# A change to a kernel

A Trainium2 kernel in raw Bass. Each change is traced through the code before it is run; then its result is given, and at the end why.

## The inputs

The reference program's inputs, by name, type and shape:

~~~text
L0_attn_x: float32 [2, 512, 256]
L0_attn_Wq: float32 [2048, 256]
L0_attn_Wk: float32 [2048, 256]
L0_attn_Wv: float32 [2048, 256]
L0_attn_Wo: float32 [256, 2048]
L0_ffn_router_w: float32 [32, 256]
L0_ffn_gate_w: float32 [32, 96, 256]
L0_ffn_up_w: float32 [32, 96, 256]
L0_ffn_down_w: float32 [32, 256, 96]
L1_attn_w_norm: float32 [256]
L1_attn_W_in: float32 [256, 1024]
L1_attn_conv_w: float32 [4, 512]
L1_attn_conv_b: float32 [512]
L1_attn_W_xp: float32 [512, 160]
L1_attn_W_dt: float32 [128, 512]
L1_attn_b_dt: float32 [512]
L1_attn_A_log: float32 [512, 16]
L1_attn_D: float32 [512]
L1_attn_W_out: float32 [512, 256]
L1_ffn_gate_cp: float32 [2033]
L1_ffn_up_cp: float32 [2033]
L1_ffn_down_cp: float32 [2033]
L2_attn_nu_log: float32 [32]
L2_attn_theta_log: float32 [32]
L2_attn_B_re: float32 [32, 256]
L2_attn_B_im: float32 [32, 256]
L2_attn_C_re: float32 [256, 32]
L2_attn_C_im: float32 [256, 32]
L2_attn_D: float32 [256]
L2_ffn_lut: float32 [16]
L2_ffn_gate_idx: int32 [688, 256]
L2_ffn_up_idx: int32 [688, 256]
L2_ffn_down_idx: int32 [256, 688]
L3_attn_w_q: float32 [256, 2048]
L3_attn_b_q: float32 [2048]
L3_attn_w_k: float32 [256, 2048]
L3_attn_b_k: float32 [2048]
L3_attn_w_v: float32 [256, 2048]
L3_attn_b_v: float32 [2048]
L3_attn_w_o: float32 [2048, 256]
L3_attn_b_o: float32 [256]
L3_ffn_router_scale: float32 [256]
L3_ffn_gate_w: float32 [256, 8]
L3_ffn_gate_up: float32 [8, 256, 512]
L3_ffn_down: float32 [8, 256, 256]
L3_ffn_per_expert_scale: float32 [8]
~~~

## The kernel

This version passes the check below. Parts that the changes do not touch are left out, as marked.

~~~python
from contextlib import ExitStack
import numpy as np
import concourse.bass as bass
from concourse import mybir
FP32 = mybir.dt.float32
FP32R = mybir.dt.float32r
BF16 = mybir.dt.bfloat16
INT32 = mybir.dt.int32
ACT = mybir.ActivationFunctionType
ALU = mybir.AluOpType
AXIS = mybir.AxisListType
P = 128
BATCH, T, D = 2, 512, 256
NT = T // P
# ... lines 15 to 23 left out
CH, NS, RANK, TAPS = 512, 16, 128, 4
KC = CH // P
# ... lines 26 to 38 left out
        self.sem = ctx.enter_context(nc.semaphore(name))
        self.base = 0
    def at(self, n):
        return self.base + n
    def close(self, n):
        self.base = self.base + n
class Chain:
    def __init__(self, eng, count, start=0):
        self.eng, self.count, self.start, self.n = eng, count, start, 0
    def link(self, instruction):
        instruction.then_inc(self.count.sem, 1)
        self.n += 1
    def wait(self):
        self.eng.wait_ge(self.count.sem, self.count.at(self.start + self.n))
    def all(self, instruction):
        self.link(instruction)
        self.wait()
class Machine:
    def __init__(self, nc, ctx, dram):
        self.nc, self.ctx, self.dram = nc, ctx, dram
        self.signals = {}
        sb = lambda name, shape, dt=FP32: ctx.enter_context(nc.sbuf_tensor(name, shape, dt))
# ... lines 61 to 67 left out
        self.ident = sb("ident", [P, P])
# ... lines 69 to 80 left out
    def sig(self, name):
        if name not in self.signals:
            self.signals[name] = Signal(self.nc, self.ctx, name)
        return self.signals[name]
# ... lines 85 to 95 left out
def reciprocal_root(nc, chain, rs):
# ... lines 97 to 99 left out
    chain.all(nc.vector.tensor_scalar(rs[:, 4], rs[:, 4], -0.5, 1.5, ALU.mult, ALU.add))
    chain.all(nc.vector.tensor_tensor(rs[:, 3], rs[:, 2], rs[:, 4], ALU.mult))
def prepare(m):
    nc, dram = m.nc, m.dram
    with ExitStack() as local_ctx:
        sb = m.local(local_ctx)
# ... lines 106 to 115 left out
        constants = [
            (m.ident[:], dram["ident"]), (m.ident_bf[:], dram["ident_bf"]), (m.mask_bf[:], dram["mask_bf"]),
            (m.bo_row[:, 0, :], dram["bo"]), (m.bo_row[:, 1, :], dram["bo"]),
            (lru_in[:], dram["lru_in"]), (lru_sign[:], dram["lru_sign"]), (lru_fold[:], dram["lru_fold"]),
        ]
        with nc.Block() as block:
            @block.sync
            def _(sp):
                for dst, src in constants:
                    sp.dma_start(dst, src).then_inc(loaded.sem, 16)
            @block.scalar
            def _(act):
                act.wait_ge(loaded.sem, loaded.at(16 * len(constants)))
                chain = Chain(act, act_chain)
                chain.all(nc.scalar.activation(lru[:, 0:1], lru_in[:, 0:1], ACT.Abs))
                chain.all(nc.scalar.activation(lru[:, 1:2], lru[:, 0:1], ACT.Exp, scale=-1.0))
                nc.scalar.activation(lru[:, 3:4], lru_in[:, 1:2], ACT.Exp).then_inc(lru_act.sem, 1)
                chain.all(nc.scalar.activation(lru[:, 2:3], lru[:, 1:2], ACT.Ln, bias=1.0))
                act.wait_ge(lru_dve.sem, lru_dve.at(1))
                chain.all(nc.scalar.activation(lru[:, 5:6], lru[:, 4:5], ACT.Identity, bias=lru[:, 2:3]))
                chain.all(nc.scalar.activation(lru[:, 6:7], lru[:, 5:6], ACT.Exp))
                nc.scalar.activation(lru[:, 7:8], lru[:, 6:7], ACT.Exp, scale=-1.0).then_inc(lru_act.sem, 1)
                act.wait_ge(lru_dve.sem, lru_dve.at(2))
                nc.scalar.activation(lru[:, 14:15], lru[:, 12:13], ACT.Sin)
                nc.scalar.activation(lru[:, 15:16], lru[:, 13:14], ACT.Sin).then_inc(lru_act.sem, 1)
                act.wait_ge(lru_dve.sem, lru_dve.at(3))
                nc.scalar.activation(m.lru_gamma[:], lru[:, 17:18], ACT.Sqrt)
                act_chain.close(chain.n)
            @block.vector
            def _(dve):
# ... lines 146 to 157 left out
                chain.all(nc.vector.scalar_tensor_tensor(lru[:, 9:10], lru[:, 8:9], -c1, lru[:, 3:4], ALU.mult, ALU.add))
                chain.all(nc.vector.scalar_tensor_tensor(lru[:, 10:11], lru[:, 8:9], -c2, lru[:, 9:10], ALU.mult, ALU.add))
                chain.all(nc.vector.scalar_tensor_tensor(lru[:, 11:12], lru[:, 8:9], -c3, lru[:, 10:11], ALU.mult, ALU.add))
                fold_turn(nc, chain, lru, 11, 16, 18)
                chain.all(nc.vector.tensor_scalar(lru[:, 19:20], lru[:, 16:17], float(np.pi / 2), None, ALU.add))
# ... lines 163 to 169 left out
                chain.all(nc.vector.tensor_scalar(lru[:, 22:23], lru[:, 21:22], -1.0, 1.0, ALU.mult, ALU.add))
# ... lines 171 to 180 left out
                for c in range(2):
# ... lines 182 to 184 left out
                    chain.all(nc.vector.tensor_tensor(blend[:, 2 + c], blend[:, 0], blend[:, 1], ALU.add))
# ... lines 186 to 192 left out
class SplineRows:
    def __init__(self, m, ctx):
        sb = m.local(ctx)
# ... lines 196 to 203 left out
    def make(self, pool, interlude):
        m, nc = self.m, self.m.nc
        load = lambda n: pool.dma_start(self.coef[:, n % 2], m.dram["spline_coef"][n])\
            .then_inc(self.coef_loaded[n % 2].sem, 16)
        pool.dma_start(self.points[:], m.dram["spline_points"]).then_inc(self.loaded.sem, 16)
# ... lines 209 to 212 left out
        for n in range(8):
            pool.wait_ge(self.coef_loaded[n % 2].sem, self.coef_loaded[n % 2].at(16 * (n // 2 + 1)))
            rows = self.rows[:, n]
            for j in range(WINDOW):
                for w in range(3):
                    out = self.term[:, j % 2, w] if j else rows[:, w]
                    chain.link(nc.gpsimd.tensor_scalar(out, self.coef[:, n % 2, j], self.points[:, n, w, j:j + 1],
                                                       1.0, ALU.mult, ALU.mult))
                chain.wait()
                if j == WINDOW // 2:
                    interlude(2 * n)
                if j:
                    chain.link(nc.gpsimd.tensor_tensor(rows, rows, self.term[:, j % 2], ALU.add))
            chain.wait()
# ... lines 227 to 233 left out
    def turn(self):
        m, nc = self.m, self.m.nc
        turned, stored = m.sig("rows_turned"), m.sig("turned_stored")
        with nc.Block() as block:
            @block.tensor
            def _(pe):
                for n in range(8):
                    if n >= 2:
                        pe.wait_ge(stored.sem, stored.at(n - 1))
                    for w in range(3):
                        for k in range(KD):
                            at = ((w % 2) * 2 + k) * P
                            last = nc.tensor.transpose(m.banks[:, 2 * (n % 2) + w // 2, at:at + P],
                                                       self.rows[:, n, w, k * P:(k + 1) * P], m.ident[:])
                    last.then_inc(turned.sem, 1)
            @block.scalar
            def _(act):
                for n in range(8):
                    act.wait_ge(turned.sem, turned.at(n + 1))
                    half, q = divmod(n, 4)
                    b = 2 * (n % 2)
                    for w in range(2):
                        out = m.spline_gu[:, :, w, half * 512:(half + 1) * 512]
                        out = out.rearrange("p k (c q) -> p k q c", q=4)[:, :, q, :]
                        src = m.banks[:, b, w * 2 * P:(w + 1) * 2 * P].rearrange("p (k c) -> p k c", k=KD)
                        nc.scalar.activation(out, src, ACT.Copy)
                    src = m.banks[:, b + 1, 0:2 * P].rearrange("p (k c) -> p k c", k=KD)
                    nc.scalar.activation(m.spline_down[:, 2 * q:2 * q + 2, half * P:(half + 1) * P], src, ACT.Copy)\
                      .then_inc(stored.sem, 1)
        turned.close(8)
        stored.close(8)
class TableWeights:
    LINKS = 4 + LUT // 2 + 7 + 1
    def __init__(self, m, ctx):
        sb = m.local(ctx)
# ... lines 269 to 273 left out
        self.carrier = sb("carrier", [P, 3])
# ... lines 275 to 277 left out
    def load(self, sp, g, par):
        src = self.m.dram["lut_idx"][bass.ds(g, 1)].rearrange("a p f -> (a p) f")
        sp.dma_start(self.idx[:, par], src).then_inc(self.idx_loaded[par].sem, 16)
    def start(self, sp):
        sp.dma_start(self.table[:], self.m.dram["lut"].broadcast_to([P, LUT])).then_inc(self.loaded.sem, 16)
# ... lines 283 to 286 left out
    def part(self, dve, g, par, pair, quarter):
        nc, chain = self.m.nc, Chain(dve, self.chain, self.LINKS * g)
        carry = lambda n: nc.vector.memset(self.carrier[:, n:n + 1], 0.0)
# ... lines 290 to 292 left out
        if quarter == 0:
            dve.wait_ge(self.idx_loaded[par].sem, self.idx_loaded[par].at(16 * (pair + 1)))
            for b in range(4):
                ins = nc.vector.tensor_scalar(bits[:, b], self.idx[:, par], 1 << b, None, ALU.bitwise_and)
                chain.link(ins)
        if quarter == 1:
            chain.wait()
            dve.sem_inc(self.read.sem, 1)
            for j in range(LUT // 2):
                chain.link(nc.vector.tensor_scalar(tree[:, j], bits[:, 0], self.delta[:, j:j + 1],
                                                   self.table[:, 2 * j:2 * j + 1], ALU.mult, ALU.add))
        if quarter == 2:
            chain.wait()
            carry(0)
            for a in (0, 2, 4, 6):
                chain.link(nc.vector.copy_predicated(tree[:, a], bits[:, 1], tree[:, a + 1]))
        if quarter == 3:
            chain.wait()
            carry(1)
            for a in (0, 4):
                chain.link(nc.vector.copy_predicated(tree[:, a], bits[:, 2], tree[:, a + 2]))
            chain.wait()
            carry(2)
            chain.link(nc.vector.copy_predicated(tree[:, 0], bits[:, 3], tree[:, 4]))
            chain.wait()
            chain.link(nc.vector.tensor_copy(self.m.lut_w[:, bass.ds(g * LUT_CHUNK, LUT_CHUNK)], tree[:, 0]))
    def close(self):
        self.loaded.close(17)
        self.chain.close(GROUPS * self.LINKS)
        self.read.close(GROUPS)
        for s in self.idx_loaded:
            s.close(16 * GROUPS // 2)
def fold_turn(nc, chain, v, src, dst, tmp):
    chain.all(nc.vector.tensor_scalar(v[:, tmp:tmp + 1], v[:, src:src + 1], float(np.pi), -TWO_PI,
                                      ALU.is_gt, ALU.mult))
    chain.all(nc.vector.tensor_tensor(v[:, dst:dst + 1], v[:, src:src + 1], v[:, tmp:tmp + 1], ALU.add))
    chain.all(nc.vector.tensor_scalar(v[:, tmp:tmp + 1], v[:, dst:dst + 1], -float(np.pi), TWO_PI,
                                      ALU.is_lt, ALU.mult))
    chain.all(nc.vector.tensor_tensor(v[:, dst:dst + 1], v[:, dst:dst + 1], v[:, tmp:tmp + 1], ALU.add))
def normalise(m, b, layer):
# ... lines 333 to 336 left out
    with ExitStack() as local_ctx:
        sb = m.local(local_ctx)
        extra = sb("extra", [P, NT, D])
        skip = sb("skip", [P, D])
        with nc.Block() as block:
            @block.sync
            def _(sp):
                if layer == 0:
                    sp.dma_start(m.x[:], m.dram["x"][b].rearrange("(t p) d -> p t d", p=P)).then_inc(loaded.sem, 16)
                if layer == 3:
                    sp.dma_start(skip[:], m.dram["lru_d"].broadcast_to([P, D])).then_inc(loaded.sem, 16)
            @block.vector
            def _(dve):
# ... lines 350 to 352 left out
                if layer:
                    for h in range(2):
                        x_pair = m.x[:, 2 * h:2 * h + 2].rearrange("p t d -> p (t d)")
                        chain.link(nc.vector.tensor_tensor(x_pair, x_pair, m.acc[:, h, :], ALU.add))
                    if layer == 2:
                        chain.wait()
                        chain.link(nc.vector.tensor_tensor(m.x[:], m.x[:], m.xn[:], ALU.add))
                    if layer == 3:
                        chain.link(nc.vector.tensor_tensor(extra[:], m.xn[:],
                                                           skip[:].unsqueeze(1).broadcast_to([P, NT, D]), ALU.mult))
                        chain.wait()
                        chain.link(nc.vector.tensor_tensor(m.x[:], m.x[:], extra[:], ALU.add))
                    chain.wait()
                for t in range(NT):
                    chain.link(nc.vector.bn_stats(m.stats[:, t], m.x[:, t]))
                chain.wait()
                for t in range(NT):
                    chain.link(nc.vector.bn_aggr(m.mv[:, t], m.stats[:, t]))
                chain.wait()
                nc.vector.tensor_scalar(m.rs[:, 0], m.mv[:, :, 1], 1e-5, None, ALU.add).then_inc(stepped.sem, 1)
# ... lines 373 to 384 left out
            @block.scalar
            def _(act):
                act.wait_ge(stepped.sem, stepped.at(1))
                nc.scalar.activation(m.rs[:, 1], m.rs[:, 0], ACT.Sqrt).then_inc(rooted.sem, 1)
                for k in range(KD):
                    act.wait_ge(turned.sem, turned.at(k + 1))
                    nc.scalar.activation(m.xnT[:, k], m.banks[:, k, :], ACT.Copy)
                    nc.scalar.activation(m.xnT_parts[0][:, k], m.banks[:, k, :], ACT.Copy)\
                      .then_inc(high_ready.sem, 1)
            @block.tensor
            def _(pe):
                for k in range(KD):
                    for t in range(NT):
                        pe.wait_ge(normed.sem, normed.at(t + 1))
                        last = nc.tensor.transpose(m.banks[:, k, t * P:(t + 1) * P],
                                                   m.xn[:, t, k * P:(k + 1) * P], m.ident[:])
                    last.then_inc(turned.sem, 1)
# ... lines 402 to 409 left out
def attention(m, layer, spline=None):
    nc = m.nc
    rotary = layer == 0
    heads_dram = m.dram[f"heads{layer}"]
# ... lines 414 to 424 left out
    with ExitStack() as local_ctx:
        sb = m.local(local_ctx)
# ... lines 427 to 446 left out
        bias_of = lambda h, which: biases[:, bass.ds(h, 1), which:which + 1].rearrange("p a n -> p (a n)")
# ... lines 448 to 455 left out
        with nc.Block() as block:
            @block.sync
            def _(sp):
                def load(h, par):
                    sp.dma_start(raw[par][:], head_rows(heads_dram, h)).then_inc(loaded[par].sem, 16)
                load(0, 0)
                if rotary:
                    sp.dma_start(rope_cos[:], m.dram["rope_cos"]).then_inc(rope_loaded.sem, 16)
                    sp.dma_start(rope_sin[:], m.dram["rope_sin"]).then_inc(rope_loaded.sem, 16)
                else:
                    sp.dma_start(biases[:], m.dram["biases3"]).then_inc(rope_loaded.sem, 16)
                load(1, 1)
                with sp.Fori(0, HEADS // 2 - 1) as i:
                    for par in range(2):
                        h = 2 * i + par
                        sp.wait_ge(qkv_split.sem, qkv_split.at(h + 1))
                        sp.wait_ge(wo_split.sem, wo_split.at(h + 1))
                        load(h + 2, par)
            @block.tensor
            def _(pe):
# ... lines 476 to 506 left out
                def turn():
                    for k in range(NT):
                        out = score_tile(3 - k)
                        for i in range(k, NT):
                            last = nc.tensor.transpose(out[:, (i - k) * P:(i - k + 1) * P],
                                                       prob_tile(i)[:, k * P:(k + 1) * P], m.ident[:])
# ... lines 513 to 568 left out
                with pe.Fori(0, HEADS // 2 - 1) as i:
# ... lines 570 to 576 left out
            @block.vector
            def _(dve):
                def spread_qk(h, par, at):
                    if not rotary:
                        for which in range(2):
                            dve.wait_ge(qk_high.sem, qk_high.at(2 * h + which + 1))
                            last = nc.vector.scalar_tensor_tensor(
                                qkT_low[:, which], qk_psum[:, which], bias_of(h, which),
                                qkT[:, which].bitcast(FP32), ALU.add, ALU.subtract)
# ... lines 586 to 594 left out
                    chain.link(nc.vector.tensor_tensor(rot[0:32, 0], qk_psum[32:64], sin(32), ALU.mult))
                    chain.link(nc.vector.tensor_tensor(rot[32:64, 0], qk_psum[0:32], sin(0), ALU.mult))
                    cos = rope_cos[:].unsqueeze(1).broadcast_to([64, 2, T])
                    chain.link(nc.vector.tensor_tensor(rot[:, 1], qk_psum[0:64], cos, ALU.mult))
                    chain.wait()
                    nc.vector.tensor_tensor(qkT[0:64], rot[:, 0], rot[:, 1], ALU.add).then_inc(qk_ready.sem, 1)
                def softmax(h, at):
                    chain = Chain(dve, dve_chain, at)
                    for n, i in enumerate((3, 2, 1, 0)):
                        if n < 3:
                            dve.wait_ge(scored.sem, scored.at(3 * h + n + 1))
                        chain.link(nc.vector.reduce_max(row_max[:, i:i + 1], score_tile(i), AXIS.X))
                    chain.wait()
# ... lines 608 to 615 left out
                def store_low(h):
# ... lines 617 to 626 left out
                    else:
                        last = nc.vector.scalar_tensor_tensor(yT_low[:], v_psum, bias_of(h, 2), yT[:].bitcast(FP32),
                                                              ALU.add, ALU.subtract)
# ... lines 630 to 633 left out
                with dve.Fori(0, HEADS // 2 - 1) as i:
# ... lines 635 to 645 left out
            @block.scalar
            def _(act):
# ... lines 648 to 697 left out
                with act.Fori(0, HEADS // 2 - 1) as i:
# ... lines 699 to 704 left out
            @block.gpsimd
            def _(pool):
                def low(columns, high, split, h, par):
                    pool.wait_ge(high.sem, high.at(h + 1))
                    nc.gpsimd.tensor_tensor(parts[par][1][:, columns], raw[par][:, columns],
                                            parts[par][0][:, columns].bitcast(FP32), ALU.subtract)                      .then_inc(split.sem, 1)
                low_qkv = lambda h, par: low(slice(0, QKV), qkv_high, qkv_split, h, par)
                low_wo = lambda h, par: low(slice(QKV, QKV + D), wo_high, wo_split, h, par)
                def lows(h, par):
                    low_qkv(h + 2, par)
                    low_wo(h + 1, 1 - par)
                low_qkv(0, 0)
                low_wo(0, 0)
                low_qkv(1, 1)
                if spline:
                    spline.make(pool, lambda h: lows(h, h % 2) if h < HEADS - 2 else None)
                else:
                    with pool.Fori(0, HEADS // 2 - 1) as i:
                        for par in range(2):
                            lows(2 * i + par, par)
                low_wo(HEADS - 1, 1)
# ... lines 726 to 742 left out
def head_rows(dram, h):
    return dram[bass.ds(h, 1)].rearrange("a p f -> (a p) f")
# ... lines 745 to 748 left out
def gated_mlp_engines(m, shape, sb, first_bank, gate_up, down, scale_of, split):
# ... lines 750 to 752 left out
    F, R = shape.cols, len(shape.rows)
# ... lines 754 to 789 left out
    def turn(pe, n, par):
        pe.wait_ge(hidden_ready.sem, hidden_ready.at(n + 1))
        for r, rows in enumerate(shape.rows):
            last = nc.tensor.transpose(turned_psum(par)[0:rows, r], hidden[par][:, r * P:r * P + rows], m.ident[:])
        last.then_inc(hidden_turned.sem, 1)
    def add(pe, n, t, par, gpar):
# ... lines 796 to 838 left out
    def close():
        n = NT * shape.groups
        for s in (gate_done, gated, hidden_ready, hidden_turned, hiddenT_ready, added):
            s.close(n)
        if split:
            low_ready.close(n)
    m.store_low = store_low
    return multiply, turn, add, activate, store_turned, gate, close, gate_done, added
def mixture(m, layer, with_table=False):
# ... lines 848 to 850 left out
    F, R = shape.cols, len(shape.rows)
    experts_dram, router_dram = m.dram[f"experts{layer}"], m.dram[f"router{layer}"]
# ... lines 853 to 862 left out
    with ExitStack() as local_ctx:
        sb = m.local(local_ctx)
# ... lines 865 to 878 left out
        scale_of = lambda g, t, e: weight[:, t, bass.ds(g * shape.experts + e, 1)]
        multiply, turn, add, activate, store_turned, gate, close, gate_done, added = gated_mlp_engines(
# ... lines 881 to 886 left out
        with nc.Block() as block:
            @block.sync
            def _(sp):
                def load(g, gpar):
                    sp.dma_start(raw[gpar][:], head_rows(experts_dram, g)).then_inc(experts_loaded[gpar].sem, 16)
                sp.dma_start(router[:], router_dram).then_inc(loaded.sem, 16)
                if layer == 3:
                    sp.dma_start(router_scale[:], m.dram["router_scale"]).then_inc(loaded.sem, 16)
                    sp.dma_start(per_expert[:], m.dram["per_expert"].broadcast_to([P, E])).then_inc(loaded.sem, 16)
                if table:
                    table.start(sp)
                for g in range(2):
                    load(g, g)
                    if table:
                        table.load(sp, g, g)
                with sp.Fori(0, GROUPS // 2 - 1) as i:
                    for gpar in range(2):
                        g = 2 * i + gpar
                        sp.wait_ge(gu_split.sem, gu_split.at(g + 1))
                        sp.wait_ge(down_split.sem, down_split.at(g + 1))
                        load(g + 2, gpar)
                        if table:
                            sp.wait_ge(table.read.sem, table.read.at(g + 1))
                            table.load(sp, g + 2, gpar)
            @block.tensor
            def _(pe):
# ... lines 913 to 921 left out
                def step(n, c, pair):
# ... lines 923 to 929 left out
                    if not (isinstance(n, int) and n == 0):
# ... lines 931 to 933 left out
                        add(pe, n - 1, prev % NT, prev % 2, prev // NT)
# ... lines 935 to 937 left out
                with pe.Fori(0, GROUPS // 2 - 1) as i:
# ... lines 939 to 942 left out
                add(pe, ITEMS - 1, NT - 1, 1, 1)
            @block.vector
            def _(dve):
                chain = Chain(dve, dve_chain)
                chain.link(nc.vector.memset(logits[:, :, E:], -3e38))
                dve.wait_ge(loaded.sem, loaded.at(16 * n_loads))
                if layer == 3:
# ... lines 950 to 954 left out
                    nc.vector.tensor_scalar(m.rs[:, 0], square_sum[:], 1.0 / D, 1e-6, ALU.mult, ALU.add)\
# ... lines 956 to 965 left out
                for t in range(NT):
                    chain.link(nc.vector.max(top[:, t], logits[:, t]))
                chain.wait()
                chain.link(nc.vector.tensor_tensor(expd[:], logits[:, :, 0:E],
                                                   top[:, :, 0:1].broadcast_to([P, NT, E]), ALU.subtract))
                chain.wait()
                chain.all(nc.vector.memset(top[:, :, TOP:], -3e38))
                for t in range(NT):
                    chain.link(nc.vector.match_replace(replaced[:, t], top[:, t], logits[:, t], 3e38))
                chain.wait()
# ... lines 976 to 1002 left out
                with dve.Fori(0, GROUPS // 2 - 1) as i:
# ... lines 1004 to 1008 left out
            @block.scalar
            def _(act):
# ... lines 1011 to 1054 left out
                with act.Fori(0, GROUPS // 2 - 1) as i:
# ... lines 1056 to 1059 left out
            @block.gpsimd
            def _(pool):
                def low(columns, high, split, g, gpar):
                    pool.wait_ge(high.sem, high.at(g + 1))
                    nc.gpsimd.tensor_tensor(parts[gpar][1][:, columns], raw[gpar][:, columns],
                                            parts[gpar][0][:, columns].bitcast(FP32), ALU.subtract)\
                      .then_inc(split.sem, 1)
                low_gu = lambda g, gpar: low(slice(0, GU), gu_high, gu_split, g, gpar)
                low_down = lambda g, gpar: low(slice(GU, GU + R * D), down_high, down_split, g, gpar)
                low_gu(0, 0)
                low_down(0, 0)
                low_gu(1, 1)
                with pool.Fori(0, GROUPS // 2 - 1) as i:
                    low_down(2 * i + 1, 1)
                    low_gu(2 * i + 2, 0)
                    low_down(2 * i + 2, 0)
                    low_gu(2 * i + 3, 1)
                low_down(GROUPS - 1, 1)
# ... lines 1078 to 1092 left out
def state_space(m):
    nc, dram = m.nc, m.dram
    loaded, in_weights = m.sig("ss_loaded"), m.sig("ss_in_loaded")
    square_step, stepped, rooted = m.sig("square_step"), m.sig("ln_var"), m.sig("ln_root")
    scaled, turned, xmT_ready = m.sig("ln_normed"), m.sig("ln_turned"), m.sig("xmT_ready")
    projected, xs_ready, z_ready = m.sig("ss_projected"), m.sig("xs_ready"), m.sig("z_ready")
    conv_ready, u_ready = m.sig("conv_ready"), m.sig("u_ready")
    low_rank, dt_in, bc_split = m.sig("low_rank"), m.sig("dt_in"), m.sig("bc_split")
    spread, b_stored, c_stored = m.sig("bc_spread"), m.sig("b_stored"), m.sig("c_stored")
    dt_done, dt_parts = m.sig("dt_done"), m.sig("dt_parts")
    softplus_step, delta_ready = m.sig("softplus_step"), m.sig("delta_ready")
    decay_ready, scanned, product_ready, summed = (m.sig("decay_ready"), m.sig("scanned"), m.sig("product_ready"),
                                                   m.sig("summed"))
# ... lines 1106 to 1122 stand in the diff
        w_norm, A = sb("w_norm", [P, KD]), sb("A", [P, KC, NS])
# ... lines 1124 to 1132 stand in the diff
            m, shape, sb, 0, lambda g, k: m.spline_gu[:, k, :, bass.ds(g * D, D)],
            lambda g, r: m.spline_down[:, bass.ds(2 * g + r, 1), :].rearrange("p a d -> p (a d)"), None, False)
# ... lines 1135 to 1141 stand in the diff
            @block.sync
            def _(sp):
                sp.dma_start(w_in, dram["w_in"]).then_inc(in_weights.sem, 16)
                for dst, src in loads:
                    sp.dma_start(dst, src).then_inc(loaded.sem, 16)
            @block.tensor
            def _(pe):
                for k in range(KD):
                    for t in range(NT):
                        pe.wait_ge(scaled.sem, scaled.at(t + 1))
                        last = nc.tensor.transpose(m.banks[:, k, t * P:(t + 1) * P], xm[:, t, k * P:(k + 1) * P],
                                                   m.ident[:])
# ... lines 1154 to 1156 left out
                for c in range(2 * KC):
                    if c >= 2:
                        if c - 2 < KC:
                            pe.wait_ge(xs_ready.sem, xs_ready.at(c - 1))
                        else:
                            pe.wait_ge(z_ready.sem, z_ready.at(c - 1 - KC))
                    for k in range(KD):
                        last = nc.tensor.matmul(m.banks[:, 4 + c % 2, :], w_in[:, k, c * P:(c + 1) * P], xmT[:, k],
                                                start=k == 0, stop=k == KD - 1)
                    last.then_inc(projected.sem, 1)
                pe.wait_ge(loaded.sem, loaded.at(16 * len(loads)))
                for k in range(KC):
                    pe.wait_ge(u_ready.sem, u_ready.at(k + 1))
                    nc.tensor.matmul(m.banks[:, 0, :], w_xp[:, k, 0:RANK], u[:, k], start=k == 0, stop=k == KC - 1)
                    last = nc.tensor.matmul(m.banks[0:2 * NS, 1, :], w_xp[:, k, RANK:], u[:, k],
                                            start=k == 0, stop=k == KC - 1)
                last.then_inc(low_rank.sem, 1)
                pe.wait_ge(dt_in.sem, dt_in.at(1))
                pe.wait_ge(z_ready.sem, z_ready.at(KC))
                for c in range(KC):
                    if c >= 2:
                        pe.wait_ge(dt_parts.sem, dt_parts.at(c - 1))
                    nc.tensor.matmul(m.banks[:, 4 + c % 2, :], w_dt[:, c * P:(c + 1) * P], rank_in[:],
                                     start=True, stop=True).then_inc(dt_done.sem, 1)
                pe.wait_ge(bc_split.sem, bc_split.at(1))
                for n in range(NS):
                    for which, stored in ((0, b_stored), (1, c_stored)):
                        if n >= 2:
                            pe.wait_ge(stored.sem, stored.at(n - 1))
                        nc.tensor.matmul(m.banks[:, 2 * which + n % 2, :], select[:, which * NS + n, :], split[:],
                                         start=True, stop=True).then_inc(spread.sem, 1)
                pe.wait_ge(b_stored.sem, b_stored.at(NS))
                pe.wait_ge(c_stored.sem, c_stored.at(NS))
                pe.wait_ge(dt_parts.sem, dt_parts.at(KC))
                pe.sem_inc(summed.sem, PRODUCTS)
                with pe.Fori(0, KC) as c:
                    pe.wait_ge(y_taken.sem, y_taken.at(c + 1))
                    for n in range(NS):
                        pe.wait_ge(product_ready.sem, product_ready.at(NS * c + n + 1))
# ... lines 1196 to 1209 stand in the diff
                        last = nc.tensor.matmul(m.acc_tile(t), yg[:, t * P:(t + 1) * P],
                                                w_out[:, bass.ds(c, 1), :].rearrange("p a d -> p (a d)"),
                                                start=False, stop=False, skip_group_check=True)
                    last.then_inc(joined.sem, 1)
            @block.scalar
            def _(act):
                for t in range(NT):
                    nc.scalar.activation(squares, m.xn[:, t], ACT.Square, accum_out=square_sum[:, t:t + 1])\
                      .then_inc(square_step.sem, 1)
                    act.wait_ge(square_step.sem, square_step.at(t + 1))
                act.wait_ge(stepped.sem, stepped.at(1))
                nc.scalar.activation(m.rs[:, 1], m.rs[:, 0], ACT.Sqrt).then_inc(rooted.sem, 1)
                act.wait_ge(loaded.sem, loaded.at(16 * len(loads)))
                for k in range(KD):
                    act.wait_ge(turned.sem, turned.at(k + 1))
                    nc.scalar.activation(xmT[:, k], m.banks[:, k, :], ACT.Copy, scale=w_norm[:, k:k + 1])\
                      .then_inc(xmT_ready.sem, 1)
                for c in range(KC):
                    act.wait_ge(projected.sem, projected.at(c + 1))
                    nc.scalar.activation(xp[:, c, TAPS - 1:], m.banks[:, 4 + c % 2, :], ACT.Copy)\
                      .then_inc(xs_ready.sem, 1)
                for c in range(KC):
                    act.wait_ge(projected.sem, projected.at(KC + c + 1))
                    nc.scalar.activation(silu_z[:, c], m.banks[:, 4 + c % 2, :], ACT.Silu).then_inc(z_ready.sem, 1)
                for c in range(KC):
# ... lines 1235 to 1237 left out
                nc.scalar.activation(rank_in[:], m.banks[:, 0, :], ACT.Copy).then_inc(dt_in.sem, 1)
                for c in range(KC):
# ... lines 1240 to 1243 left out
                act.wait_ge(dt_parts.sem, dt_parts.at(KC))
                nc.scalar.activation(du, du, ACT.Exp, scale=-1.0).then_inc(softplus_step.sem, 1)
                nc.scalar.activation(A[:], A[:], ACT.Exp).then_inc(softplus_step.sem, 1)
                act.wait_ge(softplus_step.sem, softplus_step.at(2))
                nc.scalar.activation(du, du, ACT.Ln, bias=1.0).then_inc(softplus_step.sem, 1)
                for n in range(NS):
                    act.wait_ge(spread.sem, spread.at(2 * n + 1))
                    nc.scalar.activation(Bs[:, n], m.banks[:, n % 2, :], ACT.Copy).then_inc(b_stored.sem, 1)
                act.wait_ge(delta_ready.sem, delta_ready.at(1))
                with act.Fori(0, KC) as c:
                    for n in range(NS):
                        act.wait_ge(scanned.sem, scanned.at(NS * c + n + 1))
                        nc.scalar.activation(decay[:, n % DECAYS],
# ... lines 1257 to 1269 stand in the diff
                chain = Chain(dve, dve_chain)
                dve.wait_ge(square_step.sem, square_step.at(NT))
                nc.vector.tensor_scalar(m.rs[:, 0], square_sum[:], 1.0 / D, 1e-5, ALU.mult, ALU.add)\
                  .then_inc(stepped.sem, 1)
                dve.wait_ge(stepped.sem, stepped.at(1))
                dve.wait_ge(rooted.sem, rooted.at(1))
                reciprocal_root(nc, chain, m.rs)
                for t in range(NT):
                    nc.vector.tensor_scalar(xm[:, t], m.xn[:, t], m.rs[:, 3, t:t + 1], None, ALU.mult)\
                      .then_inc(scaled.sem, 1)
                dve.wait_ge(loaded.sem, loaded.at(16 * len(loads)))
                chain.all(nc.vector.memset(xp[:, :, 0:TAPS - 1], 0.0))
                conv = delta
                for c in range(KC):
                    dve.wait_ge(xs_ready.sem, xs_ready.at(c + 1))
                    chain.all(nc.vector.tensor_scalar(conv[:, c], xp[:, c, 0:T], vec[:, c, 0:1], vec[:, c, 4:5],
                                                      ALU.mult, ALU.add))
                    for j in range(1, TAPS):
                        last = nc.vector.scalar_tensor_tensor(conv[:, c], xp[:, c, j:j + T], vec[:, c, j:j + 1],
                                                              conv[:, c], ALU.mult, ALU.add)
# ... lines 1290 to 1293 left out
                bc = m.banks[0:2 * NS, 1, :]
                chain.all(nc.vector.tensor_copy(split[0:2 * NS], bc))
                chain.all(nc.vector.tensor_tensor(rest, bc, split[0:2 * NS], ALU.subtract))
                chain.all(nc.vector.tensor_copy(mid[:], rest))
                chain.link(nc.vector.tensor_copy(split[2 * NS:4 * NS], mid[:]))
                chain.link(nc.vector.tensor_tensor(split[4 * NS:6 * NS], rest, mid[:], ALU.subtract))
                chain.wait()
                nc.vector.memset(rest[:, 0:1], 0.0).then_inc(bc_split.sem, 1)
                dve.wait_ge(softplus_step.sem, softplus_step.at(3))
                chain.link(nc.vector.tensor_scalar(A[:], A[:], -1.0, None, ALU.mult))
                chain.all(nc.vector.tensor_tensor(delta[:], delta[:], du, ALU.add))
                chain.all(nc.vector.tensor_tensor(du, delta[:], u[:], ALU.mult))
                nc.vector.memset(rest[:, 0:1], 0.0).then_inc(delta_ready.sem, 1)
                for n in range(NS):
                    dve.wait_ge(spread.sem, spread.at(2 * n + 2))
                    nc.vector.tensor_copy(Cs[:, n], m.banks[:, 2 + n % 2, :]).then_inc(c_stored.sem, 1)
                dve.wait_ge(c_stored.sem, c_stored.at(NS))
                dve.wait_ge(b_stored.sem, b_stored.at(NS))
                dve.sem_inc(scanned.sem, DECAYS)
                dve.sem_inc(y_taken.sem, 1)
                ahead = chain.n
                with dve.Fori(0, KC) as c:
# ... lines 1316 to 1336 stand in the diff
                            nc.vector.scalar_tensor_tensor(hidden[t % 2][:], blended[t % 2][:], 0.5,
# ... lines 1338 to 1348 stand in the diff
                     (z_ready, KC), (conv_ready, KC), (u_ready, KC), (low_rank, 1), (dt_in, 1), (bc_split, 1),
                     (spread, 2 * NS), (b_stored, NS), (c_stored, NS), (dt_done, KC), (dt_parts, KC),
                     (softplus_step, 3), (delta_ready, 1), (decay_ready, KC * NS), (scanned, KC * NS + DECAYS),
                     (product_ready, KC * NS), (summed, KC * NS + PRODUCTS), (y_taken, KC + 1), (gated_y, KC),
                     (joined, KC)):
            s.close(n)
def clear_acc(m, pe):
    for h in range(2):
        m.nc.tensor.matmul(m.acc[:, h, :], m.one_row[:], m.zero_row[:], start=True, stop=False,
                           skip_group_check=True)
def linear_recurrence(m):
    nc, dram = m.nc, m.dram
# ... lines 1361 to 1365 left out
    with ExitStack() as local_ctx:
        sb = m.local(local_ctx)
# ... lines 1368 to 1371 left out
        multiply, turn, add, activate, store_turned, gate, close, gate_done, _ = gated_mlp_engines(
# ... lines 1373 to 1375 left out
        with nc.Block() as block:
            @block.sync
            def _(sp):
                sp.dma_start(w_b[:], dram["lru_b"]).then_inc(loaded.sem, 16)
                sp.dma_start(w_c[:], dram["lru_c"]).then_inc(loaded.sem, 16)
            @block.tensor
            def _(pe):
                clear_acc(m, pe)
                pe.wait_ge(loaded.sem, loaded.at(32))
                for k in range(KD):
                    last = nc.tensor.matmul(lru_psum, w_b[:, k], m.xnT[:, k], start=k == 0, stop=k == KD - 1)
                last.then_inc(projected.sem, 1)
                for s in range(STEPS):
                    pe.wait_ge(h_ready.sem, h_ready.at(s + 1))
                    shift = 1 << s
                    nc.tensor.matmul(lru_psum[:, shift:], m.lru_step[:, s], h[:, 0:T - shift], start=True, stop=True)\
                      .then_inc(stepped.sem, 1)
                pe.wait_ge(h_ready.sem, h_ready.at(STEPS + 1))
                for t in range(NT):
                    nc.tensor.matmul(m.acc_tile(t), h[:, t * P:(t + 1) * P], w_c[:], start=False, stop=False,
                                     skip_group_check=True)
                multiply(0, 0, 0)
                for n in range(ITEMS):
                    if n + 1 < ITEMS:
                        multiply((n + 1) % NT, (n + 1) % 2, (n + 1) // NT)
                    turn(pe, n, n % 2)
                    if n:
                        add(pe, n - 1, (n - 1) % NT, (n - 1) % 2, (n - 1) // NT)
                add(pe, ITEMS - 1, NT - 1, 1, 1)
            @block.vector
            def _(dve):
                dve.wait_ge(loaded.sem, loaded.at(32))
                dve.wait_ge(projected.sem, projected.at(1))
                nc.vector.tensor_scalar(w_c[STATES:], w_c[STATES:], -1.0, None, ALU.mult)
                nc.vector.tensor_scalar(h[:], lru_psum, m.lru_gamma[:], None, ALU.mult).then_inc(h_ready.sem, 1)
                for s in range(STEPS):
                    dve.wait_ge(h_ready.sem, h_ready.at(s + 1))
                    dve.wait_ge(stepped.sem, stepped.at(s + 1))
                    shift = 1 << s
                    nc.vector.tensor_tensor(h[:, shift:], h[:, shift:], lru_psum[:, shift:], ALU.add)\
                      .then_inc(h_ready.sem, 1)
                for n in range(ITEMS):
                    gate(dve, n, None, n % NT, n % 2)
            @block.scalar
            def _(act):
                for n in range(ITEMS):
                    activate(act, n, n % 2)
                    if n:
                        store_turned(act, n - 1, (n - 1) % 2)
                store_turned(act, ITEMS - 1, 1)
# ... lines 1426 to 1429 left out
def finish(m, b, out, add_mixer=True):
    nc = m.nc
    joined, stored = m.sig("sequence_joined"), m.sig("sequence_stored")
    with nc.Block() as block:
        @block.vector
        def _(dve):
            for h in range(2):
                x_pair = m.x[:, 2 * h:2 * h + 2].rearrange("p t d -> p (t d)")
                nc.vector.tensor_tensor(x_pair, x_pair, m.acc[:, h, :], ALU.add).then_inc(joined.sem, 1)
        @block.sync
        def _(sp):
            for h in range(2):
                sp.wait_ge(joined.sem, joined.at(h + 1))
                sp.dma_start(out[b, h * 2 * P:(h + 1) * 2 * P].rearrange("(t p) d -> p t d", p=P),
                             m.x[:, 2 * h:2 * h + 2]).then_inc(stored.sem, 16)
            sp.wait_ge(stored.sem, stored.at(32))
    joined.close(2)
    stored.close(32)
def clear_stage(m):
    with m.nc.Block() as block:
        @block.tensor
        def _(pe):
            clear_acc(m, pe)
STOP = 4
def hybrid_stack_kernel(nc, dram, out):
    with ExitStack() as ctx:
        m = Machine(nc, ctx, dram)
# ... lines 1457 to 1477 left out
def shape_constants():
    f32, bf16 = np.float32, np.dtype("bfloat16")
    out = {"ident": np.eye(P, dtype=f32), "ident_bf": np.eye(P).astype(bf16)}
# ... lines 1481 to 1487 left out
    rows = np.arange(6 * NS)[:, None, None] % (2 * NS) == np.arange(2 * NS)[None, :, None]
    out["select"] = np.broadcast_to(rows, (6 * NS, 2 * NS, P)).astype(bf16)
# ... lines 1490 to 1493 left out
    base, frac, at = spline_grid()
# ... lines 1495 to 1510 left out
    at = i - 1 - base[:, None]
# ... lines 1512 to 1518 left out
def laid_out(v):
# ... lines 1520 to 1548 left out
    out["w_xp"] = by_rows(v["L1_attn_W_xp"])
    out["w_dt"] = v["L1_attn_W_dt"]
    out["w_out"] = by_rows(v["L1_attn_W_out"])
    vec = np.concatenate([v["L1_attn_conv_w"], v["L1_attn_conv_b"][None], v["L1_attn_b_dt"][None],
                          v["L1_attn_D"][None]])
    out["ss_vec"] = np.ascontiguousarray(vec.reshape(7, KC, P).transpose(2, 1, 0))
    out["a_log"] = by_rows(v["L1_attn_A_log"])
    base, _, _ = spline_grid()
# ... lines 1557 to 1572 left out
def kernel(**inputs):
# ... lines 1574 to 1579 left out
    dram = {name[3:]: nc.dram_tensor(name, a.shape, mybir.dt.from_np(a.dtype), kind="ExternalInput").ap()
            for name, a in arrays.items()}
    out = nc.dram_tensor("out", (BATCH, T, D), FP32, kind="ExternalOutput").ap()
    hybrid_stack_kernel(nc, dram, out)
    result = run_bass_kernel_spmd(nc, [arrays], core_ids=[0])
    return result.results[0]["out"]
~~~

## The check

Each version is built for the chip and then run in the instruction-level simulator with its race detector on. The run must end, and the outputs must be finite and agree with the reference within bounds. A version can fail by a data race, a semaphore race, a deadlock, NaN or inf, wrong values, a read of memory that it has not written, or a refusal by the build. The simulator fills memory that was never written with NaN and refuses most reads of bytes that still belong to an earlier tile.

## Change 1, to the kernel above

~~~diff
--- before.py
+++ after.py
@@ -1106,17 +1106,21 @@
     y_taken, gated_y, joined = m.sig("y_taken"), m.sig("gated_y"), m.sig("joined")
     dve_chain = m.sig("dve_chain")
     shape = Hidden(KC, D, (P, P), 1, ACT.Tanh)
-    DECAYS, PRODUCTS = 2, 4
-    CHAIN_TILE = NS + NT
+    DECAYS, INFLOWS, PRODUCTS = 4, 4, 2
+    MULTIPLY, GATE, TURN, ADD = (0, 3, 6, 9), (3, 6, 9, 12), (4, 7, 10, 13), (6, 9, 12, 15)
+    TANH, STORE = (5, 8, 11, 14), (8, 11, 14, 15)
+    CHAIN_TILE = NT
+    inflow_ready = m.sig("inflow_ready")
     with ExitStack() as local_ctx:
         sb = m.local(local_ctx)
         xp = sb("xp", [P, KC, T + TAPS - 1])
         u, silu_z, delta = sb("u", [P, KC, T]), sb("silu_z", [P, KC, T]), sb("delta", [P, KC, T])
         Bs, Cs = sb("Bs", [P, NS, T]), sb("Cs", [P, NS, T])
-        decay, inflow = sb("decay", [P, DECAYS, T]), sb("inflow", [P, 2, T])
-        state, product = sb("state", [P, 2, T]), sb("product", [P, PRODUCTS, T])
-        yg = sb("yg", [P, T])
-        w_xp, w_dt, w_out = sb("w_xp", [P, KC, RANK + 2 * NS]), sb("w_dt", [P, CH]), sb("w_out", [P, KC, D])
+        rings = sb("rings", [P, DECAYS + INFLOWS + PRODUCTS, T])
+        decay, inflow, product = rings[:, 0:DECAYS], rings[:, DECAYS:DECAYS + INFLOWS], rings[:, DECAYS + INFLOWS:]
+        state = sb("state", [P, 2, T])
+        yg, carrier = sb("yg", [P, T]), sb("carrier", [P, NS])
+        w_out = sb("w_out", [P, KC, D])
         split = sb("split", [3 * 2 * NS, T], BF16)
         mid = sb("mid", [2 * NS, T], BF16)
         vec = sb("vec", [P, KC, 7])
@@ -1124,9 +1128,11 @@
         square_sum = sb("square_sum", [P, NT])
         blended = [sb(f"blended{i}", [P, D]) for i in range(2)]
         xm = decay[:, 0:2].rearrange("p a t -> p (a t)").rearrange("p (t d) -> p t d", t=NT)
-        xmT, rank_in = inflow, yg
+        xmT, rank_in = decay[:, 2:4], yg
+        w_xp = product.rearrange("p a t -> p (a t)")[:, 0:KC * (RANK + 2 * NS)]
+        w_xp, w_dt = w_xp.rearrange("p (k c) -> p k c", k=KC), Bs[:, NS - 1]
         squares, rest = state[:, 0, 0:D], state[0:2 * NS, 1]
-        select = product[0:6 * NS].rearrange("p a t -> p (a t)").bitcast(BF16).rearrange("p (r c) -> p r c", c=P)
+        select = inflow[0:6 * NS].rearrange("p a t -> p (a t)").bitcast(BF16).rearrange("p (r c) -> p r c", c=P)
         w_in = Cs[:, NS - 4:].rearrange("p a t -> p (a t)").rearrange("p (k c) -> p k c", k=KD)
         du = xp[:, :, 0:T]
         multiply, turn, add, activate, store_turned, _, close, gate_done, _ = gated_mlp_engines(
@@ -1135,7 +1141,7 @@
         gated, hidden_ready = m.sig("gated"), m.sig("hidden_ready")
         act_out, hidden = m.last_mlp
         y_psum = m.banks[:, 4, :]
-        loads = [(w_xp[:], dram["w_xp"]), (w_dt[:], dram["w_dt"]), (w_out[:], dram["w_out"]),
+        loads = [(w_xp, dram["w_xp"]), (w_dt, dram["w_dt"]), (w_out[:], dram["w_out"]),
                  (select, dram["select"]), (vec[:], dram["ss_vec"]), (w_norm[:], dram["w_norm"]),
                  (A[:], dram["a_log"])]
         with nc.Block() as block:
@@ -1196,14 +1202,14 @@
                         nc.tensor.matmul(y_psum, m.ident[:], product[:, n % PRODUCTS], start=n == 0, stop=n == NS - 1)\
                           .then_inc(summed.sem, 1)
                         item = NT * c
-                        if n in (0, 2, 6, 10):
-                            t = (0, 2, 6, 10).index(n)
+                        if n in MULTIPLY:
+                            t = MULTIPLY.index(n)
                             multiply(t, t % 2, c)
-                        if n in (3, 7, 11, 13):
-                            t = (3, 7, 11, 13).index(n)
+                        if n in TURN:
+                            t = TURN.index(n)
                             turn(pe, item + t, t % 2)
-                        if n in (5, 9, 12, 14):
-                            t = (5, 9, 12, 14).index(n)
+                        if n in ADD:
+                            t = ADD.index(n)
                             add(pe, item + t, t, t % 2, c)
                     pe.wait_ge(gated_y.sem, gated_y.at(c + 1))
                     for t in range(NT):
@@ -1257,13 +1263,13 @@
                                              delta[:, bass.ds(c, 1), :].rearrange("p a t -> p (a t)"), ACT.Exp,
                                              scale=A[:, bass.ds(c, 1), n:n + 1].rearrange("p a n -> p (a n)"))\
                           .then_inc(decay_ready.sem, 1)
-                        if n in (1, 3, 7, 11):
-                            t = (1, 3, 7, 11).index(n)
+                        if n in TANH:
+                            t = TANH.index(n)
                             act.wait_ge(gate_done.sem, gate_done.at(NT * c + t + 1))
                             nc.scalar.activation(act_out[t % 2][:], m.banks[:, t % 2, 0:D], ACT.Tanh, scale=0.5)\
                               .then_inc(gated.sem, 1)
-                        if n in (4, 8, 12, 14):
-                            t = (4, 8, 12, 14).index(n)
+                        if n in STORE:
+                            t = STORE.index(n)
                             store_turned(act, NT * c + t, t % 2)
             @block.vector
             def _(dve):
@@ -1316,21 +1322,17 @@
                     tile = Chain(dve, dve_chain, ahead + CHAIN_TILE * c)
                     row = lambda a: a[:, bass.ds(c, 1), :].rearrange("p a t -> p (a t)")
                     scalar = lambda j: vec[:, bass.ds(c, 1), j:j + 1].rearrange("p a n -> p (a n)")
-                    du_c = xp[:, bass.ds(c, 1), 0:T].rearrange("p a t -> p (a t)")
-                    tile.link(nc.vector.tensor_tensor(inflow[:, 0], du_c, Bs[:, 0], ALU.mult))
                     for n in range(NS):
-                        tile.wait()
+                        dve.wait_ge(inflow_ready.sem, inflow_ready.at(NS * c + n + 1))
                         dve.wait_ge(decay_ready.sem, decay_ready.at(NS * c + n + 1))
-                        nc.vector.tensor_tensor_scan(state[:, n % 2], decay[:, n % DECAYS], inflow[:, n % 2], 0.0,
+                        nc.vector.tensor_tensor_scan(state[:, n % 2], decay[:, n % DECAYS], inflow[:, n % INFLOWS], 0.0,
                                                      ALU.mult, ALU.add).then_inc(scanned.sem, 1)
-                        if n + 1 < NS:
-                            tile.link(nc.vector.tensor_tensor(inflow[:, (n + 1) % 2], du_c, Bs[:, n + 1], ALU.mult))
                         dve.wait_ge(scanned.sem, scanned.at(NS * c + n + 1 + DECAYS))
                         dve.wait_ge(summed.sem, summed.at(NS * c + n + 1))
                         nc.vector.tensor_tensor(product[:, n % PRODUCTS], state[:, n % 2], Cs[:, n], ALU.mult)\
                           .then_inc(product_ready.sem, 1)
-                        if n in (2, 4, 8, 12):
-                            t = (2, 4, 8, 12).index(n)
+                        if n in GATE:
+                            t = GATE.index(n)
                             dve.wait_ge(gated.sem, gated.at(NT * c + t + 1))
                             tile.all(nc.vector.scalar_tensor_tensor(blended[t % 2][:], act_out[t % 2][:], 1.0,
                                                                     m.banks[:, t % 2, D:2 * D], ALU.add, ALU.mult))
@@ -1338,11 +1340,24 @@
                                                            m.banks[:, t % 2, 0:D], ALU.mult, ALU.mult)\
                               .then_inc(hidden_ready.sem, 1)
                     dve.wait_ge(summed.sem, summed.at(NS * c + NS + PRODUCTS))
-                    nc.vector.scalar_tensor_tensor(state[:, 0], row(u), scalar(6), y_psum, ALU.mult, ALU.add)\
+                    nc.vector.scalar_tensor_tensor(yg[:], row(u), scalar(6), y_psum, ALU.mult, ALU.add)\
                       .then_inc(y_taken.sem, 1)
                     dve.wait_ge(y_taken.sem, y_taken.at(c + 2))
-                    nc.vector.tensor_tensor(yg[:], state[:, 0], row(silu_z), ALU.mult).then_inc(gated_y.sem, 1)
+                    nc.vector.tensor_tensor(yg[:], yg[:], row(silu_z), ALU.mult).then_inc(gated_y.sem, 1)
                 dve_chain.close(ahead + KC * CHAIN_TILE)
+            @block.gpsimd
+            def _(pool):
+                pool.wait_ge(delta_ready.sem, delta_ready.at(1))
+                pool.wait_ge(b_stored.sem, b_stored.at(NS))
+                pool.wait_ge(c_stored.sem, c_stored.at(NS))
+                with pool.Fori(0, KC) as c:
+                    for n in range(NS):
+                        pool.wait_ge(scanned.sem, scanned.at(NS * c + n + 1))
+                        nc.gpsimd.tensor_tensor(carrier[:, n:n + 1], m.ident[:, 0:1], m.ident[:, 0:1], ALU.mult)
+                        nc.gpsimd.tensor_tensor(inflow[:, n % INFLOWS],
+                                                xp[:, bass.ds(c, 1), 0:T].rearrange("p a t -> p (a t)"),
+                                                Bs[:, n], ALU.mult).then_inc(inflow_ready.sem, 1)
+        inflow_ready.close(KC * NS)
         close()
         for s, n in ((in_weights, 16), (loaded, 16 * len(loads)), (square_step, NT), (stepped, 1), (rooted, 1),
                      (scaled, NT), (turned, KD), (xmT_ready, KD), (projected, 2 * KC), (xs_ready, KC),
~~~

### Trace

1. Hunks in order.
- H1: `DECAYS` 2→4, `INFLOWS` 4, `PRODUCTS` 4→2, new stage tuples, `CHAIN_TILE = NT`, signal `inflow_ready`. One tensor `rings` holds `decay` (rows 0-3), `inflow` (4-7) and `product` (8-9). `carrier` is new.
- H2: `xmT` lies over `decay[:, 2:4]`, `w_xp` over `product`, `w_dt` over `Bs[:, 15]`, `select` over `inflow`.
- H3: `loads` uses the new views.
- H4: PE positions of `multiply`, `turn`, `add`.
- H5: ACT positions of Tanh and `store_turned`.
- H6: DVE loses the inflow products and waits on `inflow_ready`; the gate moves.
- H7: the y result goes into `yg` in place of `state[:, 0]`; a new Pool block writes `carrier` and `inflow`; `inflow_ready.close(64)`.

2. Shapes and space. `w_xp` needs 4×160 = 640 of the 1024 fp32 in `product`. `w_dt` is [128, 512], as `Bs[:, 15]` is. `select` needs 32×128 bf16 = 8192 B, and `inflow` is 4×2048 B = 8192 B. `xmT` keeps two rows. The rings grow from 8 to 10 rows (+4096 B); `w_xp` (2560 B) and `w_dt` (2048 B) go; `carrier` adds 64 B. The net change is −448 B.

3. Aliases before the loop.
- `xmT` is last read by the projection matmuls. ACT waits `projected.at(KC + c + 1)` up to 8 long before its first write to `decay[:, 2]`.
- `w_xp` is last read by the matmul that raises `low_rank`. The first `product` write follows `c_stored.at(NS)` on DVE, which follows `spread`, raised by later matmuls. The Trainium skill, page "PSUM — Partial Sum Buffer", states that matmuls start and complete in program order.
- `w_dt` is last read by the `dt_done` matmuls. ACT writes `Bs[:, 15]` after `spread.at(31)`, raised by a later matmul.
- `select` is read up to spread 32. Pool waits `c_stored.at(NS)`, and DVE's sixteenth copy waited `spread.at(32)`. All four aliases are ordered.

4. Pool block. Operands are fp32 in SBUF, none in PSUM. `du` is final at `delta_ready`: the `chain.all` on `du = delta*u` precedes the memset that raises it. `Bs` is final at `b_stored.at(NS)`. With i = 16c+n, Pool waits `scanned.at(i+1)`, with 4 preloaded by `dve.sem_inc(scanned.sem, DECAYS)`.
- i=0..3 pass on the preload.
- i=4 needs 5, so scan 0, the reader of slot 0, is done.
- i=63 needs 64, so scan 59 (slot 3) is done.

`carrier[:, n]` is rewritten 16 items later. Pool at i+16 waits for scan i+12, which waited `inflow_ready.at(i+13)`. ACT's `decay` ring has the same arithmetic. DVE's `scanned.at(i+1+DECAYS)` still means its own scan i. The closes read 64+4, 64+2 and 64, and the chain has 4 links per trip, matching `NT`.

5. Removed `tile.wait()`. Does scan i+2 overwrite `state[:, n % 2]` while product i still reads it? The old wait covered only inflow links and blended links. Scan i+2 follows DVE's wait `summed.at(i+2)` at item i+1. With a preload of 2 this means matmul i−1, so it covers only product i−1. With ring waits alone the pair is ordered by DVE program order: scan i+1 lies between them and DVE waits for it (`scanned.at(i+2+DECAYS)`), on a strict FIFO queue. That wait remains, so the pair stays ordered. The `product` ring: product i waits `summed.at(i+1)`, which is matmul i−2, the reader of the same slot.

6. Deadlock check of the new schedule. PE at item n runs the sum, then multiply, turn, add. `turn(t)` waits `hidden_ready.at(n + 1)`.
- t=0: PE multiplies at n=0, ACT runs Tanh at its n=5, DVE gates at its n=3.
- ACT reaches n=5 after `scanned.at(6)`, which is scan 1; DVE does that at n=1. DVE at n=3 has needed decay 3 and `summed.at(4)`, which is matmul 1. Tanh 0 arrives, gate 0 completes, and PE turns at n=4 after product 4.
- ACT stores t=0 at its n=8. This needs `scanned.at(9)`, scan 4, and turn 0. Product 4 needs matmul 2 only. `add(0)` at PE n=6 then proceeds.
- t=1: multiply at PE 3; Tanh 1 at ACT 8 comes before store 0; gate 1 at DVE 6 needs decay 6, made earlier.
- t=2: multiply at PE 6 after product 6, which DVE issues before gate 1; gate 0 has freed bank 0. Tanh 2 at ACT 11 needs scan 7, which follows gate 1.
- t=3: multiply at PE 9; Tanh 3 and store 2 at ACT 14 need scan 10 and turn 2 (PE 10, after gate 2 at DVE 9). Gate 3 is at DVE 12, turn 3 at PE 13, store 3 at ACT 15, add 3 at PE 15. Decay 15 precedes store 3, and DVE 12 needs no later decay.

No cycle appears. The bodies of `multiply`, `add` and `store_turned` are left out.

7. Double buffers of the MLP.
- `act_out[0]`: Tanh 2 waits `gate_done` of multiply 2, which comes after turn 0 on PE, which waited `hidden_ready` 0.
- `hidden[0]`: gate 2 waits Tanh 2, hence multiply 2, after turn 0.
- `turned_psum(0)`: turn 2 (PE 10) follows add 0 (PE 6).
- Bank 1: multiply 3 (PE 9) follows turn 1 (PE 7).

Each reuse has an ordering edge.

8. The `yg` write. The readers are PE's `matmul(m.acc_tile(t), yg[...], w_out...)` of trip c, after `gated_y.at(c + 1)`. The next writer is the `scalar_tensor_tensor` of trip c+1, behind `summed.at(NS*(c+1) + NS + PRODUCTS)`, the sixteenth sum matmul of that trip, later on PE than those readers. For c=0 this is value 18, against `rank_in` readers, which are also earlier matmuls. The in-place multiply waits `y_taken.at(c + 2)`. `yg` is ordered on both sides.

9. The end of a trip on DVE. `state[:, 0]` no longer carries y. Scan 0 of trip c+1 overwrites it after product 14, and DVE has waited for matmul 15. `y_psum` reuse is still held by `y_taken.at(c + 1)`.

10. Semaphore waits. Pool becomes a third waiter on `scanned`. Its increments are DVE's preload and DVE's scans. The preload `sem_inc` follows waits on `c_stored` and `b_stored`, and precedes scan 0 in the queue. `inflow_ready` has one incrementing engine. The Trainium skill, page "GPSIMD Engine Reference", warns that consecutive Pool instructions do not order cores against each other; neither Pool instruction reads what the other wrote.

11. Weighing. The aliases, rings, counts and schedule all close on printed lines, apart from the hidden MLP bodies, whose reuse edges hold through PE order. The riskiest new access is Pool's first write of `inflow[:, 0]` over `select`, closed by `pool.wait_ge(c_stored.sem, c_stored.at(NS))`. The next riskiest is the `state` reuse in step 5. The forecast is a pass.

Verdict before the run: it passes the check (chance of passing: 70 in 100).

### Result

The version passed the check.

## Why change 1 passed

A near version failed with a data race:

~~~text
RaceCondition: Single-core race (core 0)
READ(carrier_8) without proper synchronization with prior op WRITE(carrier_8) which is Pool instruction #247, but this READ is only synchronized with Pool instructions through #246.
Prior Instruction I-3613 :  PL Memset out=[dt.float32@carrier_8_set:[[2, 128], [1, 2]]] mode=Const constant=0 
Current Instruction I-3627 :  PL TensorTensor wait:S[scanned]>=R[Pool_tmp_3624] out=[dt.float32@carrier_8_set:[[2, 128], [1, 1]]] in=[dt.float32@carrier_8_set+1:[[2, 128], [1, 1]], dt.float32@carrier_8_set+1:[[2, 128], [1, 1]]] op=AluOpType.mult 
~~~

From that version to this one:

~~~diff
--- before.py
+++ after.py
@@ -1120,5 +1120,5 @@
         decay, inflow, product = rings[:, 0:DECAYS], rings[:, DECAYS:DECAYS + INFLOWS], rings[:, DECAYS + INFLOWS:]
         state = sb("state", [P, 2, T])
-        yg, carrier = sb("yg", [P, T]), sb("carrier", [P, 2])
+        yg, carrier = sb("yg", [P, T]), sb("carrier", [P, NS])
         w_out = sb("w_out", [P, KC, D])
         split = sb("split", [3 * 2 * NS, T], BF16)
@@ -1348,5 +1348,4 @@
             @block.gpsimd
             def _(pool):
-                nc.gpsimd.memset(carrier[:], 0.0)
                 pool.wait_ge(delta_ready.sem, delta_ready.at(1))
                 pool.wait_ge(b_stored.sem, b_stored.at(NS))
@@ -1355,5 +1354,5 @@
                     for n in range(NS):
                         pool.wait_ge(scanned.sem, scanned.at(NS * c + n + 1))
-                        nc.gpsimd.tensor_tensor(carrier[:, 0:1], carrier[:, 1:2], carrier[:, 1:2], ALU.mult)
+                        nc.gpsimd.tensor_tensor(carrier[:, n:n + 1], m.ident[:, 0:1], m.ident[:, 0:1], ALU.mult)
                         nc.gpsimd.tensor_tensor(inflow[:, n % INFLOWS],
                                                 xp[:, bass.ds(c, 1), 0:T].rearrange("p a t -> p (a t)"),
~~~

The place most exposed is the new Pool block, where two instructions follow each other with no semaphore between them. The near version ran `nc.gpsimd.memset(carrier[:], 0.0)` and then read `carrier[:, 1:2]`. The waits between them (`delta_ready`, `b_stored`, `c_stored`, `scanned`) are raised by ACT and DVE, and the memset raises nothing. The message names this pair: the READ by I-3627 is synchronized through Pool #246, and the memset I-3613 is #247. The rule comes from the message: Pool queue order does not order a write before a later read. The Trainium skill, page "GPSIMD Engine Reference", warns of this for partitions that a different core wrote. Here each core reads its own partitions, so the message is stricter than the page; harm on a chip is not run.

This version drops the memset and reads `m.ident[:, 0:1]`, which `prepare` loads and Pool never writes. It also writes `carrier[:, n:n + 1]`, so a column is rewritten only 16 items later. Before item i+16, Pool waits `scanned.at(i+17)`, which is scan i+12. That scan waited `inflow_ready.at(i+13)`, raised by Pool's product i+12, queued after the carrier write i. The near version rewrote `carrier[:, 0:1]` at every item; that is likely a second race, not run.

The trace in hindsight. Steps 4 and 10 decided it: the 16-item reuse of `carrier`, and neither Pool instruction reading what the other wrote. Step 11 ranked the `select` alias as riskiest, while the near run failed on `carrier`.

Step 5 is false in "covered only inflow links and blended links". The old `tile.wait()` at item i+2 met the inflow link issued after scan i+1, which follows product i on DVE. The step's closing wait, `scanned.at(i+2+DECAYS)` for scan i+1, gives the same edge.

Steps 6 and 7 rested on the left-out bodies of `multiply`, `add` and `store_turned`. The run settles those and the `state` reuse for the simulator only.

To carry over. When a change adds a Pool block, check each instruction's inputs against earlier Pool writes: a Pool write that raises no semaphore is not ordered before a later Pool read by waits on other engines that do not lead back to an increment by a Pool instruction queued after that write. Check also how many items pass before a scratch column is rewritten, and which wait covers it.
